# A change to a kernel

A Trainium2 kernel in raw Bass. Each change is traced through the code before it is run; then its result is given, and at the end why.

## The inputs

The reference program's inputs, by name, type and shape:

~~~text
x: float32 [8, 128, 128]
cond_1024: float32 [8, 128]
fside_Bx1x1024x16_0: float32 [8, 1, 128, 16]
L0_cond_router_W: float32 [256, 8]
L0_cond_router_bias: float32 [8]
L0_cond_w1: float32 [128, 256]
L0_cond_w3: float32 [128, 256]
L0_cond_w2: float32 [256, 128]
L0_cond_W1e: float32 [8, 128, 128]
L0_cond_W2e: float32 [8, 128, 128]
L0_ffn_router_w: float32 [8, 128]
L0_ffn_w1: float32 [128, 1536]
L0_ffn_w2: float32 [1536, 128]
L1_cond_W_z: float32 [128, 128]
L1_cond_U_z: float32 [128, 128]
L1_cond_C_z: float32 [128, 128]
L1_cond_b_z: float32 [128]
L1_cond_W_r: float32 [128, 128]
L1_cond_U_r: float32 [128, 128]
L1_cond_C_r: float32 [128, 128]
L1_cond_b_r: float32 [128]
L1_cond_W: float32 [128, 128]
L1_cond_U: float32 [128, 128]
L1_cond_C: float32 [128, 128]
L1_cond_b: float32 [128]
L1_ffn_W1: float32 [8, 128, 512]
L1_ffn_b1: float32 [8, 512]
L1_ffn_W2: float32 [8, 512, 128]
L1_ffn_b2: float32 [8, 128]
L1_ffn_gate_w: float32 [128, 8]
L1_ffn_gate_b: float32 [8]
L1_ffn_temperature: float32 []
L2_cond_W: float32 [128, 128]
L2_cond_fc_bias: float32 [128]
L2_ffn_gate_w: float32 [128, 8]
L2_ffn_gate_b: float32 [8]
L2_ffn_w1: float32 [8, 128, 512]
L2_ffn_b1: float32 [8, 512]
L2_ffn_w2: float32 [8, 512, 128]
L2_ffn_b2: float32 [8, 128]
L3_cond_Wx: float32 [128, 128]
L3_cond_Wh: float32 [128, 128]
L3_cond_b: float32 [128]
L3_ffn_P_w: float32 [64, 128]
L3_ffn_U1: float32 [12, 64]
L3_ffn_U2: float32 [12, 64]
L3_ffn_U3: float32 [12, 64]
L3_ffn_W1: float32 [12, 512, 128]
L3_ffn_W2: float32 [12, 128, 512]
L3_ffn_b2: float32 [12, 128]
~~~

## The kernel

This version passes the check below. Parts that the changes do not touch are left out, as marked.

~~~python
from contextlib import ExitStack
import concourse.bass as bass
from concourse import mybir
F32 = mybir.dt.float32
F32R = mybir.dt.float32r
ALU = mybir.AluOpType
ACT = mybir.ActivationFunctionType
AX = mybir.AxisListType
P = 128
B, T, D = 8, 128, 128
CT = 32
CHUNKS = T // CT
N = CT * B
# ... lines 14 to 17 left out
F = 512
# ... lines 19 to 26 left out
HALF = CT // 2
# ... lines 28 to 39 left out
def layer_units(stream, k, first=0, last=LU):
    return [(stream, i, k) for i in range(first, last)]
UNITS = L0_UNITS[:-HOLD] + layer_units("A", 0) + L0_UNITS[-HOLD:]
UNITS += layer_units("B", 0, 0, LU - HOLD)
for k in range(1, CHUNKS):
    UNITS += layer_units("A", k) + layer_units("B", k - 1, LU - HOLD)
    UNITS += layer_units("B", k, 0, LU - HOLD if k < CHUNKS - 1 else LU)
SLOTS = len(UNITS) + 2
AT = {u: n for n, u in enumerate(UNITS)}
A_START = AT["A", 0, 0]
C3 = AT["A", 0, CHUNKS - 1]
# ... lines 51 to 56 stand in the diff
SETS = {0: 2, 4: 2, 8: 2, 12: 1, 14: 1}
SET_ENDS = [i + 2 * experts - 1 for i, experts in SETS.items()]
SET_EXPERTS = {i + 2 * experts - 1: experts for i, experts in SETS.items()}
RNN_AGAIN = AT["B", LU - 1, CHUNKS - 2] + 4
def unit(n):
    return UNITS[n] if 0 <= n < len(UNITS) else ("", 0, 0)
def fills_y(u):
    return u[0] in "CFcf" and u[:2] != ("C", 0) or u[0] in "AB" and u[1] in SET_ENDS
DOWNS = [n for n, u in enumerate(UNITS) if fills_y(u)]
def filled_by(stream, i, k):
    return DOWNS.index(AT[stream, min(end for end in SET_ENDS if end >= i), k])
def gru_steps(n):
    if n >= A_START:
        return [n - A_START + CT] if n - A_START < (CHUNKS - 1) * CT else []
    return []
GATES = {step * 4 * (A_START - GRU_SLOT) // CT: step for step in range(CT)}
def beat(n, quarter):
    if not GRU_SLOT <= n < A_START:
# ... lines 75 to 80 stand in the diff
    if C3 <= n < C3 + CT // 2:
        return [CT + 2 * (n - C3), CT + 2 * (n - C3) + 1]
    if RNN_AGAIN <= n < len(UNITS):
        return [2 * (CT + n - RNN_AGAIN), 2 * (CT + n - RNN_AGAIN) + 1]
    return []
def rnn_place(step):
    return at((N if step // CT % 2 == 0 else 0) + step % CT * B, B)
RNN_L3 = 2 * (CT + len(UNITS) - RNN_AGAIN)
L3_SCORE, L3_DW = [C3 + i for i in (5, 13)]
W2_SLOTS = [C3 + CT // 2 + i for i in (-4, -3, -2, -1, 6, 7, 8, 9, 10, 11, 12, 13)]
# ... lines 91 to 97 left out
def x_mid(n):
    names = [(name, unit(n - lag)[2]) for name, lag, place in (
        ("c_half", 4, ("c", 2)), ("f_half", 4, ("f", 2)), ("logits_half", 5, ("c", 2)),
# ... lines 101 to 119 left out
def m_of(*name):
    return M_PRO + X.index(name)
# ... lines 122 to 126 left out
def at(start, n):
    return slice(start, start + n)
# ... lines 129 to 134 left out
        self.engine, self.sem, self.n = engine, sem, 0
# ... lines 136 to 139 left out
def adaln_ffn_program(nc, a, out):
    with ExitStack() as ctx:
        def sb(name, shape, dtype=F32, scope=ctx):
            return scope.enter_context(nc.sbuf_tensor(name, shape, dtype))
# ... lines 144 to 150 left out
        sel_pair = sb("sel_pair", [P, N], F32R)
        rank_mask = sb("rank_mask", [P, B])
        earlier = sb("earlier", [P, E3, E3])
# ... lines 154 to 169 left out
        with ExitStack() as first:
            ones_row = sb("ones_row", [1, P], scope=first)
            cond = sb("cond", [B, D], scope=first)
            cond_tok = sb("cond_tok", [D, P], scope=first)
            l3_u_in = sb("l3_u_in", [NR3 * E3, DA], scope=first)
            l3_uT = sb("l3_uT", [DA, NR3 * E3], scope=first)
            l0_rw = sb("l0_rw", [P, 2, E], scope=first)
        product = sb("product", [P, 2 * N])
        h3 = sb("h3", [P, B + T * B])
        xT = h3[:, B:]
        x3 = sb("x3", [P, T * B])
        x_in = x3[:, :].rearrange("p (b d) -> p b d", b=B)
        x1 = sb("x1", [P, T * B])
# ... lines 183 to 193 left out
        pairT = sb("pairT", [P, 3 * B])
        blend = sb("blend", [P, 4 * B])
        cand_keep = sb("cand_keep", [P, 4 * B])
        update, minus_kept = [t[:, :].rearrange("p (b four) -> p four b", four=4)[:, i, :]
                              for t, i in ((blend, 1), (cand_keep, 2))]
# ... lines 199 to 224 left out
        with ExitStack() as early:
# ... lines 226 to 236 left out
            gru_w = sb("gru_w", [P, 3, D], scope=early)
# ... lines 238 to 265 left out
        comb_x = sb("comb_x", [P, T * B // P * E])
# ... lines 267 to 275 left out
        pair_w = sb("pair_w", [P, 4 * D], F32R)
# ... lines 277 to 279 left out
        def mix_places(l, c):
            if (l, c) == (0, 0):
                places = (x3[:, 0:2 * N], 2), (x3[:, 2 * N:], 2), (l3_cmp_a[:, 0:3 * N], 3), (z1m, 1)
            elif (l, c) == (1, CHUNKS - 1):
                places = (x1[:, 0:2 * N], 2), (h_gru[:, 0:2 * N], 2), (z1m_c0[:, :], 2), (x1[:, at(2 * N, N)], 1), (flat(acc_b), 1)
            elif l == 0:
# ... lines 286 to 294 left out
        MIXES = [(0, 0)] + [m for c in range(1, CHUNKS) for m in ((1, c - 1), (0, c))] + [(1, CHUNKS - 1)]
        def mix_loads(l, c, group):
            done = [len(mix_places(*m)) for m in MIXES[:MIXES.index((l, c)) + 1]]
            return len(done) if group < 2 else sum(n - 2 for n in done)
# ... lines 299 to 302 left out
        ZR = psum("ZR")
        HH = psum("HH")
# ... lines 305 to 315 left out
        m_full, m_free = sem("m_full"), sem("m_free")
# ... lines 317 to 320 left out
        gru_zr, gru_gates, gru_rh = sem("gru_zr"), sem("gru_gates"), sem("gru_rh")
        gru_seeds = sem("gru_seeds")
        gru_hh, gru_cand, gru_h, gru_kept = sem("gru_hh"), sem("gru_cand"), sem("gru_h"), sem("gru_kept")
        l1_split, z_scaled, pre_full, l2_gelu = sem("l1_split"), sem("z_scaled"), sem("pre_full"), sem("l2_gelu")
        pair_turned = sem("pair_turned")
# ... lines 326 to 343 left out
        first_loads = [
            (cond[:, :], a["cond_1024"]),
            (rows[:, 0:E], a["L0_cond_router_bias"].unsqueeze(0)),
            (rows[:, E:2 * E], a["L1_ffn_gate_b"].unsqueeze(0)),
            (rows[:, 2 * E:3 * E], a["L2_ffn_gate_b"].unsqueeze(0)),
            (rows[:, 3 * E:], a["L1_ffn_temperature"].unsqueeze(0)),
# ... lines 350 to 352 left out
        small_loads = [
# ... lines 354 to 358 left out
            (pair_bias[:, 0:D], a["L1_cond_b_z"].unsqueeze(0).to_broadcast([40, D])),
            (pair_bias[:, D:2 * D], a["L1_cond_b_r"].unsqueeze(0).to_broadcast([40, D])),
            (pair_bias[:, 2 * D:3 * D], a["L1_cond_b"].unsqueeze(0).to_broadcast([40, D])),
            (pair_bias[:, 3 * D:], a["L2_cond_fc_bias"].unsqueeze(0).to_broadcast([40, D])),
# ... lines 363 to 375 left out
        late_loads = [(gru_w[:, g, :], a["L1_cond_W" + suffix]) for g, suffix in enumerate(("_z", "_r", ""))]
        late_loads += [(gru_u[:, g, :], a["L1_cond_U" + suffix]) for g, suffix in enumerate(("_z", "_r", ""))]
        late_loads += [
            (gate_w[:, 0, :], a["L1_ffn_gate_w"]),
            (gate_w[:, 1, :], a["L2_ffn_gate_w"]),
            (rnn_b[:, :], a["L3_cond_b"].unsqueeze(1)),
# ... lines 382 to 388 left out
        def bank_of(*name):
            return M[m_of(*name) % 2]
        block = ctx.enter_context(nc.Block())
        @block.sync
        def _(sp):
            x_by_step = a["x"].rearrange("b t d -> t b d")
            sp.dma_start(x_in[0:CT, :, :], x_by_step[0:CT, :, :]).then_inc(ld_x[0], 16)
            sp.dma_start(x_in[CT:T, :, :], x_by_step[CT:T, :, :]).then_inc(ld_x[1], 16)
# ... lines 397 to 411 left out
            for half, t in enumerate((l1_dn_first, l1_dn_last)):
# ... lines 413 to 428 left out
            def store_mix(l, c):
                done = MIXES.index((l, c)) + 1
                sp.wait_ge(mix_ready, done)
                for b in range(P // 32):
                    sp.dma_start(dmix[done - 1, :, :, at(b * 32, 32)].rearrange("i e t -> (i e) t"),
                                 mix_turned[at(b * 32, TILES * E), :]).then_inc(mix_stored, 16)
            def load_mix(l, c, pieces=range(E)):
                done = MIXES.index((l, c)) + 1
                sp.wait_ge(mix_stored, 16 * (P // 32) * done)
                e = 0
                for piece, (place, experts) in enumerate(mix_places(l, c)):
                    if piece in pieces:
                        sp.dma_start(place.rearrange("p (i n) -> p i n", i=TILES),
                                     dmix[done - 1, :, at(e, experts), :].rearrange("i e n -> i (e n)").unsqueeze(0)
                                     .to_broadcast([P, TILES, experts * P])).then_inc(mix_loaded[min(piece, 2)], 16)
                    e += experts
            def load_w2(third, first):
                for b in range(W2_LOADS):
                    sp.wait_ge(u_full, first + b)
# ... lines 448 to 450 left out
            for n in range(A_START, C3 + LU):
# ... lines 452 to 454 left out
                for l, stream in enumerate("AB"):
# ... lines 456 to 463 left out
            def load_spread(c):
# ... lines 465 to 470 left out
                sp.dma_start(l3_bc[:, :, :].rearrange("p e n -> p (e n)"),
                             dw1[c, :, :, :].rearrange("i e n -> (i e n)").unsqueeze(0).to_broadcast([P, N * E3])).then_inc(dw_loaded, 16)
# ... lines 473 to 492 left out
        def _(pool):
# ... lines 494 to 504 left out
            own(pool.memset(sel_pair[:, :].bitcast(F32), 0.0))
            pool.memset(pair_w[:, :].bitcast(F32), 0.0).then_inc(zeros, 1)
# ... lines 507 to 511 left out
            pair = sel_pair[:, :].rearrange("p (t b) -> p t b", b=B)
# ... lines 513 to 529 left out
            g = T * B // P - TILES
# ... lines 531 to 533 left out
            own(nc.gpsimd.tensor_tensor(out=least, in0=least, in1=earlier[:, 0:E, 0:E].unsqueeze(1).to_broadcast([P, g, E, E]),
# ... lines 535 to 539 left out
            pool.wait_ge(m_free, m_of("mid", 1) + 1)
            pool.wait_ge(zeros, 3)
            own(nc.gpsimd.tensor_tensor(out=pair_bias[:, 3 * D:], in0=pair_bias[:, 3 * D:], in1=cond_pair[:, :], op=ALU.add))
            own(nc.gpsimd.tensor_copy(pair_w[0:40, :], pair_bias[:, :]))
            nc.gpsimd.tensor_tensor(out=pair_w[32:40, :], in0=pair_bias[32:40, :], in1=pair_w[32:40, :],
# ... lines 545 to 575 left out
        def _(sc):
            sc.dma_start(l0_w13[:, 0, :], a["L0_cond_w1"]).then_inc(ld_w13[0], 16)
            sc.dma_start(l0_w13[:, 1, :], a["L0_cond_w3"]).then_inc(ld_w13[1], 16)
            sc.wait_ge(ident_made, 1)
            nc.scalar.activation(table[:, :], ident[:, 0:1], ACT.Tanh)
            def load_small(loads):
                for dst, src in loads:
                    sc.dma_start(dst, src).then_inc(ld_small, 16)
            sc.wait_ge(zeros, 1)
            load_small(small_loads[:9])
            def sigmoid_c():
                sc.wait_ge(m_free, M_PRO)
                nc.scalar.activation(sig_a[:, 0:T * B // P * E], score[:, 0:T * B // P * E], ACT.Sigmoid).then_inc(l0_sig, 1)
            def mid_copies(n):
                if n == MID_SLOT + 1:
                    m = bank_of("mid", 0)
                    sc.wait_ge(m_full, m_of("mid", 0) + 1)
                    sc.wait_ge(m_free, m_of("mid", 0))
                    nc.scalar.activation(l2_uT[:, :], m[:, 0:P], ACT.Copy)
                    nc.scalar.activation(l2_wT[:, :], m[:, P:2 * P], ACT.Copy).then_inc(m_free, 1)
                if n == MID_SLOT + 2:
                    m = bank_of("mid", 2)
                    sc.wait_ge(m_full, m_of("mid", 2) + 1)
                    sc.wait_ge(m_free, m_of("mid", 1) + 1)
                    nc.scalar.activation(b1T[:, :], m[:, 0:2 * E * Q], ACT.Copy)
                    nc.scalar.activation(b2T[:, :], m[:, at(2 * E * Q, 2 * E)], ACT.Copy)
                    nc.scalar.activation(l3_uT[:, :], m[0:DA, 256:256 + NR3 * E3], ACT.Copy).then_inc(m_free, 1)
                if n == MID_SLOT + 5:
                    sc.wait_ge(m_full, m_of("mid", 3) + 1)
                    sc.wait_ge(m_free, m_of("mid", 3))
                    nc.scalar.activation(pairT[:, :], bank_of("mid", 3)[:, at(64, 3 * B)], ACT.Copy).then_inc(pair_turned, 1)
                    nc.scalar.activation(l3_sT[:, :], bank_of("mid", 3)[:, 0:NR3 * E3], ACT.Copy).then_inc(m_free, 1)
            def gru_gates_of(step):
                sc.wait_ge(gru_zr, 2 * step + 1)
# ... lines 610 to 620 stand in the diff
            def rnn_step(step):
                sc.wait_ge(rnn_pre, step + 1)
                nc.scalar.activation(h3[:, at((step + 1) * B, B)], ZR[:, rnn_place(step)], ACT.Tanh,
                                     bias=rnn_b[:, 0:1]).then_inc(rnn_h, 1)
            def hidden(n):
                stream, i, k = unit(n)
                if (stream, i) == ("C", 1) or not stream:
                    return
                sc.wait_ge(u_full, n + 1)
                if (stream, i) in (("C", 0), ("c", 0)):
                    cols = slice(0, N if stream == "c" else 512)
                    nc.scalar.activation(act[:, cols], U[n % 2][:, cols], ACT.Tanh, scale=0.5).then_inc(e_full, 1)
                elif stream in "Cc":
                    nc.scalar.activation(gated[:, n % 4, :], U[n % 2][:, :], ACT.Gelu).then_inc(ga_full, 1)
                elif stream == "f":
                    if (i, k) == (0, 0):
                        sc.wait_ge(ranked_c, 1)
                    nc.scalar.activation(relu[:, (3 * k + i) % 2, :], U[n % 2][:, :], ACT.Relu).then_inc(relu_done, 1)
                elif stream == "F":
                    nc.scalar.activation(relu[:, i % 2, :], U[n % 2][:, :], ACT.Relu).then_inc(relu_done, 1)
                else:
                    for h in range(2):
                        col = (stream == "B") * E * Q + 2 * i + h
                        last = nc.scalar.activation(gated[:, n % 4, h * N:(h + 1) * N], U[n % 2][:, h * N:(h + 1) * N],
                                                    ACT.Gelu, bias=b1T[:, col:col + 1])
                    last.then_inc(ga_full, 1)
            def square_l0(n):
                stream, i, k = unit(n)
                if stream in ("F", "f"):
                    done = k * 6 + i if stream == "F" else 3 * k + i
                    sc.wait_ge(relu_done, done + 1)
                    nc.scalar.activation(gated[:, n % 4, :], relu[:, done % 2, :], ACT.Square).then_inc(ga_full, 1)
            def sigmoid_l0(n):
                if n in SIG_SLOT[:2]:
                    sc.wait_ge(m_free, m_of("logits_half", SIG_SLOT.index(n)) + 1)
                    nc.scalar.activation(sig_a[:, 0:E], score[:, 0:E], ACT.Sigmoid).then_inc(l0_sig, 1)
                elif n in SIG_SLOT:
                    sc.wait_ge(m_free, m_of("logits", SIG_SLOT.index(n) - 1) + 1)
                    nc.scalar.activation(sig_a[:, 0:TILES * E], score[:, 0:TILES * E], ACT.Sigmoid).then_inc(l0_sig, 1)
            def table_of(func):
                nc.scalar.activation(table[:, :], ident[:, 0:1], func)
            def softmax_tanh(count, n, r=R12):
                sc.wait_ge(soft_gap, count)
                nc.scalar.activation(r[1][:, 0:n], r[5][:, 0:n], ACT.Tanh, scale=0.5).then_inc(soft_tanh, 1)
            def routing(n):
                for l, stream in enumerate("AB"):
# ... lines 667 to 670 left out
            def l2_input(n):
                if unit(n - 4)[:2] == ("A", LU - 1):
                    k = unit(n - 4)[2]
                    sc.wait_ge(pre_full, k + 1)
                    nc.scalar.activation(l2_in[:, :], bank_of("zp", k)[:, 0:N], ACT.Gelu).then_inc(l2_gelu, 1)
            def scaled_first_high(j):
                sc.wait_ge(weighted_full, j + 1)
                sc.wait_ge(u_full, AT["B", 2 * j + 1, CHUNKS - 1] + 1)
                nc.scalar.activation(scaled[0][:, 2 * j:2 * j + 2, :].rearrange("p e n -> p (e n)"), l3_weighted[:, j % 2, :],
                                     ACT.Copy).then_inc(scaled_hi, 1)
            def l3_high(n):
                if n - 1 in AHEAD:
                    scaled_first_high(AHEAD.index(n - 1))
                if n in W1_SLOTS:
                    e = W1_SLOTS.index(n)
                    sc.wait_ge(w1_turned, e + 1)
                    nc.scalar.activation(l3_up[0][:, e, :], l3_up_turned[:, e, :], ACT.Copy).then_inc(w1_hi, 1)
                if n - 1 in W2_SLOTS:
                    e = W2_SLOTS.index(n - 1)
                    sc.wait_ge(w2_turned, e + 1)
                    nc.scalar.activation(l3_dn[0][:, e, :, :], l3_dn_turned[:, e, :, :], ACT.Copy).then_inc(w2_hi, 1)
            for n in range(A_START):
                for quarter in range(4):
                    gates, cand_step = beat(n, quarter)
                    if gates is not None:
# ... lines 696 to 701 stand in the diff
                    if quarter == 1 and n - 1 == SIG_LATE:
                        square_l0(n - 1)
                    if quarter == 0 and n == SIG_SLOT[3]:
                        sigmoid_l0(n)
                    if quarter == 0 and n in (GRU_SLOT - 1, GELU_AGAIN):
                        table_of(ACT.Gelu)
                    if quarter == 2 and n == SIG_LATE:
                        table_of(ACT.Sigmoid)
                    if quarter == 0:
                        mid_copies(n)
                    if quarter == 2 and n != SIG_LATE:
                        hidden(n)
                    if quarter == 3 and n == 0:
                        load_small(small_loads[9:])
                    if quarter == 3 and n == 0:
                        sigmoid_c()
                    if quarter == 3 and n not in (SIG_LATE, SIG_SLOT[3]):
# ... lines 719 to 726 stand in the diff
                    gru_gates_of(step)
                    l3_high(n - 1)
                    for early in [r for r in rnn if r < CT]:
                        rnn_step(early)
                    gru_cand_of(step)
                for step in [r for r in rnn[:1] if r >= CT]:
                    rnn_step(step)
                l2_input(n)
                hidden(n)
# ... lines 736 to 747 left out
            def scaled_high(c, j):
                sc.wait_ge(weighted_full, c * (E3 // 2) + j + 1)
                nc.scalar.activation(scaled[0][:, 2 * j:2 * j + 2, :].rearrange("p e n -> p (e n)"), weighted[:, j % 2, :],
                                     ACT.Copy).then_inc(scaled_hi, 1)
            def l3(c, step, route_next):
                for half in range(2):
# ... lines 754 to 757 left out
                    sc.wait_ge(u_full, U0_L3 + c * 2 + half + 1)
                    sc.wait_ge(y_full, Y0_L3 + c * Y_L3)
                    nc.scalar.activation(gated[:, half, :], U[half][:, :], ACT.Gelu).then_inc(l3_hid, 1)
                    sc.wait_ge(l3_hid, 2 * c + half + 1)
                    nc.scalar.activation(hid3[0][:, half, :], gated[:, half, :], ACT.Copy).then_inc(l3_hid_hi, 1)
# ... lines 763 to 770 left out
            def rnn_rest(step):
                if step < T:
# ... lines 773 to 777 left out
            sc.wait_ge(y_free, Y0_L3 + CHUNKS * Y_L3 + 1)
            for b in range(P // CT // 2, P // CT):
                sc.dma_start(out[(TILES - 1) * (P // CT) + b, T - CT:T, :],
                             acc_a[b * CT:(b + 1) * CT, TILES - 1, :]).then_inc(out_last, 16)
        @block.vector
        def _(dve):
# ... lines 784 to 795 left out
            def over(t, g, n):
                return t[:, 0:g].unsqueeze(2).to_broadcast([P, g, n])
            def by_tile(bank):
                return bank[:, 0:TILES * D].rearrange("p (i d) -> p i d", i=TILES)
            def pairs(t, g, n):
                return t[:, 0:g * n * n].rearrange("p (g a b) -> p g a b", g=g, a=n)
            def not_less(scores, g, n, least):
                s = grp(scores, g, n)
                return tt(pairs(least, g, n), s.unsqueeze(2).to_broadcast([P, g, n, n]),
                          s.unsqueeze(3).to_broadcast([P, g, n, n]), ALU.is_ge)
            def rank_compare(scores, g, n, room, parts=range(3)):
# ... lines 807 to 809 left out
                if 1 in parts:
                    own(tt(least, least, earlier[:, 0:n, 0:n].unsqueeze(1).to_broadcast([P, g, n, n]), ALU.mult))
                if 2 in parts:
                    own(tt(both, least, least.rearrange("p g a b -> p g b a"), ALU.subtract))
            def rank_mask_top(g, n, room, r=R12, parts=range(2)):
# ... lines 815 to 818 left out
                if 1 in parts:
                    own(tt(grp(mask, g, n), grp(rank, g, n), limit.unsqueeze(1).to_broadcast([P, g, n]), ALU.is_lt))
# ... lines 821 to 846 left out
            def gru_reset(step):
                h = h_of(step - 1)
                dve.wait_ge(gru_gates, 2 * step + 1)
                if step:
                    dve.wait_ge(gru_h, step)
                stt(rh[:, :], reset[:, :], 1.0, h, ALU.add, ALU.mult).then_inc(gru_rh, 1)
                dve.wait_ge(gru_gates, 2 * step + 2)
                stt(minus_kept, update, 1.0, h, ALU.subtract, ALU.mult).then_inc(gru_kept, 1)
            def gru_update(step):
                dve.wait_ge(gru_cand, step + 1)
# ... lines 857 to 868 stand in the diff
                half = step % CT == CT - 1
                if half:
                    dve.wait_ge(gru_h, step + 1)
                src = h_states[:, at(half * (N // 2), N // 2)]
                cols = at(half * (N // 2), N // 2)
                v.tensor_copy(l1_x[:, cols], src).then_inc(l1_split, 1)
            def x_part(i, steps):
                return v.tensor_copy(xT.rearrange("d (t b) -> d b t", b=B)[:, at(4 * i, 4), steps],
                                     Y[i][:, :].rearrange("d (b t) -> d b t", b=4)[:, :, steps])
            dve.wait_ge(x_turned, 1)
            v.tensor_copy(xT[:, 0:N].rearrange("d (t b) -> d b t", b=B),
                          ZR[:, 0:N].rearrange("d (b t) -> d b t", b=B)).then_inc(x_first, 1)
            for i in range(2):
                dve.wait_ge(x_turned, i + 2)
                x_part(i, at(CT, T - CT)).then_inc(x_rest, 1)
            dve.wait_ge(consts, 4)
            for first, n, chosen in ((0, E, 2), (E, E3, 3)):
                limit = limits[:, at(first, n)]
# ... lines 887 to 890 left out
            v.tensor_copy(cond_tok[:, :].rearrange("d (t b) -> d t b", b=B),
                          condT[:, :].unsqueeze(1).to_broadcast([P, P // B, B])).then_inc(set_up, 1)
            own(v.tensor_copy(bc[:, :], M[0][:, B:B + 3 * E + 1]))
            v.tensor_copy(l0f_rw[:, :], M[0][:, 64:64 + E]).then_inc(m_free, 1)
            own(v.reciprocal(inv_temp[:, :], bc[:, 3 * E:]))
            v.tensor_copy(h3[:, 0:B], condT[:, :]).then_inc(set_up, 1)
            GX = T * B // P
            SX = GX * E
            def scores_c():
                dve.wait_ge(m_full, M_PRO)
                own(v.tensor_copy(okay[:, :], M[1][:, SX:SX + E]))
                tt(grp(score, GX, E), grp(M[1], GX, E), okay[:, :].unsqueeze(1).to_broadcast([P, GX, E]), ALU.add).then_inc(m_free, 1)
            def route_c(tiles, parts):
# ... lines 904 to 907 left out
                if 0 in parts:
                    dve.wait_ge(l0_sig, 1)
                    own(tt(grp(gap, GX, E), grp(sig_a, GX, E), bc[:, 0:E].unsqueeze(1).to_broadcast([P, GX, E]), ALU.add))
# ... lines 911 to 934 left out
            def add_expert(j, pieces, part, acc, comb, first=False):
# ... lines 936 to 940 left out
                if first and part < TILES:
# ... lines 942 to 947 left out
                elif part % TILES == TILES - 1:
                    own(ins)
            def add_half(j, t, experts, part, acc, comb, first=False):
# ... lines 951 to 955 left out
                if first and part == 0:
# ... lines 957 to 975 left out
            def finish(n):
                stream, i, k = unit(n)
                done = gated_by_silu(unit(n))
                if (stream, i) in (("C", 0), ("c", 0)):
                    cols = slice(0, N if stream == "c" else 512)
                    dve.wait_ge(e_full, done)
                    stt(silu[:, cols], act[:, cols], 1.0, U[n % 2][:, cols], ALU.add, ALU.mult).then_inc(silu_done, 1)
                if (stream, i) == ("c", 0):
                    dve.wait_ge(silu_done, done)
                    stt(gated[:, n % 4, 0:N], silu[:, 0:N], 0.5, U[n % 2][:, N:], ALU.mult, ALU.mult).then_inc(gd_full, 1)
                if (stream, i) == ("C", 1):
                    dve.wait_ge(u_full, n + 1)
                    dve.wait_ge(silu_done, done)
                    stt(gated[:, n % 4, :], silu[:, :], 0.5, U[n % 2][:, :], ALU.mult, ALU.mult).then_inc(gd_full, 1)
            def add_l0(n, part):
# ... lines 991 to 1011 left out
                elif stream == "C":
                    experts = [(c, t, k * TILES + t, 2 * (i - 2) + e2) for c, e2, t in PAIR]
                    add_expert(j, experts, part, acc_a, comb_x)
                elif i < 2:
                    add_expert(j, [(c, t, t, 2 * i + e2) for c, e2, t in PAIR], part, acc_b, comb_f[k % 2], i == 0)
                elif part < TILES:
                    add_expert(j, [(t * D, t, t, 2 + i) for t in range(TILES)], part, acc_b, comb_f[k % 2])
            def taken(*name):
                dve.wait_ge(m_full, m_of(*name) + 1)
                return bank_of(*name)
            def later_set_up():
                m = taken("mid", 1)
                dve.wait_ge(m_free, m_of("mid", 0) + 1)
                tt(pair_bias[:, 0:3 * D], pair_bias[:, 0:3 * D], m[0:40, 0:3 * D], ALU.add).then_inc(m_free, 1)
            def take_sums(n):
# ... lines 1027 to 1030 left out
                if (stream, i, k) == ("c", 2, 1):
                    dve.wait_ge(m_free, m_of("mid", 2) + 1)
                if (stream, i, k) == ("f", 2, 0):
                    dve.wait_ge(m_free, m_of("mid", 3) + 1)
                if (stream, i) == ("c", 2):
                    ts(c0[0][:, half], taken("c_half", k)[:, 0:P], 1.0 / 3.0, ALU.mult).then_inc(m_free, 1)
                if (stream, i) == ("f", 2):
                    tt(x1[:, half], xT[:, half], taken("f_half", k)[:, 0:P], ALU.add).then_inc(m_free, 1)
                if (stream, i) == ("C", 5):
                    ts(c0[k % 2][:, :], taken("c", k)[:, 0:N], 1.0 / 3.0, ALU.mult).then_inc(m_free, 1)
                if (stream, i) == ("F", 5):
                    tt(x1[:, at(k * N, N)], xT[:, at(k * N, N)], taken("f", k)[:, 0:N], ALU.add).then_inc(m_free, 1)
                stream, i, k = unit(n - 5)
                if (stream, i) == ("C", 5):
                    v.tensor_copy(score[:, 0:S], taken("logits", k)[:, 0:S]).then_inc(m_free, 1)
                if (stream, i) == ("c", 2):
                    v.tensor_copy(score[:, 0:E], taken("logits_half", k)[:, 0:E]).then_inc(m_free, 1)
# ... lines 1048 to 1069 left out
            def route_f_quarter(n, quarter):
                for i, slot in enumerate(SIG_SLOT):
                    place = 4 * (n - slot - 1) + quarter - 1
# ... lines 1073 to 1084 left out
            def weigh(n):
                stream, i, k = unit(n)
                l, j, first = int(stream == "B"), DOWNS.index(n), i // 2 + 1 - SET_EXPERTS[i]
                if first <= 4:
                    dve.wait_ge(mix_loaded[first // 2], 16 * mix_loads(l, k, first // 2))
                dve.wait_ge(y_full, j + 1)
                for e in range(SET_EXPERTS[i]):
                    by_tile = [t[:, at(e * N, N)].rearrange("p (i t) -> p i t", i=TILES) for t in (product, Y[j % 2])]
                    last = stt(by_tile[0], by_tile[1], b2T[:, at(l * E + first + e, 1)],
                               mix_of(l, k, first + e, 1)[:, 0, :, :], ALU.add, ALU.mult)
                last.then_inc(y_free, 1)
                dve.wait_ge(y_free, j + 1)
            def add_weighed(n, part):
                stream, i, k = unit(n)
                l, x = int(stream == "B"), chunk_of(x1, k)
# ... lines 1100 to 1117 left out
            def routing_scores(l, k):
                bank = taken(f"logits{l}", k)
                tt(grp(score, TILES, E), grp(bank, TILES, E),
                   bc[:, (1 + l) * E:(2 + l) * E].unsqueeze(1).to_broadcast([P, TILES, E]), ALU.add).then_inc(m_free, 1)
                dve.wait_ge(m_free, m_of(f"logits{l}", k) + 1)
# ... lines 1123 to 1125 left out
            def layer_sums(n):
                stream, i, k = unit(n - 3)
                if (stream, i) == ("A", LU - 1):
                    tt(z1m[:, :].rearrange("p (t b) -> p t b", b=B), taken("zp", k)[:, N:].rearrange("p (t b) -> p t b", b=B),
                       rank_mask[:, 0:B].unsqueeze(1).to_broadcast([P, CT, B]), ALU.mult).then_inc(z_scaled, 1)
                stream, i, k = unit(n - 4)
                if (stream, i) == ("A", LU - 1):
                    dve.wait_ge(l2_gelu, k + 1)
                    v.tensor_copy(l2_x[:, :], l2_in[:, :]).then_inc(m_free, 1)
            def turn_weights(weights, turned, on_groups):
                own(v.transpose(turned[:, :, :].rearrange("p i t -> p (i t)"), weights.rearrange("p i t -> p (i t)")))
                return tt(on_groups[:, :].rearrange("p (i b t) -> p i b t", i=TILES, t=32),
                          turned[:, :, :].unsqueeze(2).to_broadcast([P, TILES, P // 32, 32]),
                          group_mask[:, :].unsqueeze(1).unsqueeze(3).to_broadcast([P, TILES, P // 32, 32]), ALU.mult)
            def turn_mix(l, k):
                done = MIXES.index((l, k))
                dve.wait_ge(comb_ready, routed(l, k))
                if done:
                    dve.wait_ge(mix_stored, 16 * (P // 32) * done)
                v.transpose(mix_turned[:, :], mix[:, :]).then_inc(mix_ready, 1)
            def routing(n):
                for l, stream in enumerate("AB"):
# ... lines 1148 to 1174 left out
            def l3_scores(idx, bank):
                dve.wait_ge(m_full, idx + 1)
                v.tensor_copy(R3[0][:, :], bank[:, 0:GR * E3]).then_inc(m_free, 1)
                dve.wait_ge(m_free, idx + 1)
# ... lines 1179 to 1186 left out
            def taken_late(n):
                if n == L3_SCORE:
                    l3_scores(m_of("score", 0), bank_of("score", 0))
# ... lines 1190 to 1193 left out
            def twice(x):
                return x.rearrange("p (i t) -> p i t", i=TILES).unsqueeze(1).to_broadcast([P, 2, TILES, P])
# ... lines 1196 to 1227 left out
            for n in range(A_START):
                for quarter in range(4):
                    gates, cand_step = beat(n, quarter)
# ... lines 1231 to 1235 left out
                    if quarter == 0:
# ... lines 1237 to 1242 left out
                    route_f_quarter(n, quarter)
                    if quarter == 2:
                        take_sums(n)
                    if n != 3:
                        add_l0(n - 3, quarter)
                    if quarter == 3 and REST_C + 2 <= n < REST_C + 6:
                        route_c(range(TILES, GX), (n - REST_C,))
            for n in range(A_START, SLOTS):
                steps = gru_steps(n)
# ... lines 1252 to 1278 left out
            def l3_scale(c, j):
                done = c * (E3 // 2) + j
                if j == 0:
                    dve.wait_ge(dw_loaded, 16 * (c + 1))
                dve.wait_ge(scaled_all, done - 1 - E3 // 2 + len(POOL_FIRST))
# ... lines 1284 to 1287 left out
            def l3(c, route_next):
# ... lines 1289 to 1304 left out
                v.tensor_copy(acc_a[:, :, :], by_tile(M[0])).then_inc(m_free, 1)
                dve.wait_ge(m_free, sums + 1)
# ... lines 1307 to 1309 left out
                for j, (i, e0, count) in enumerate(down_groups(c)):
# ... lines 1311 to 1328 left out
        def _(pe):
# ... lines 1330 to 1334 left out
            def use_columns(columns):
                nonlocal width
                width = columns
            def tmm(out, lhsT, rhs, start=True, stop=True, shared=False):
                cols = lhsT.shape[-1]
                if width == whole:
                    return mm(out, lhsT, rhs, start, stop, shared)
                for col in range(0, cols, width):
                    part = at(col, min(width, cols - col))
                    last = mm(out[part, :], lhsT[:, part], rhs, start, stop, shared)
                return last
# ... lines 1346 to 1349 left out
            def mm3(out, lhsT, rhs, first, last, shared=False):
                mm(out, lhsT[0], rhs[0], first, False, shared)
# ... lines 1352 to 1355 left out
            def wait_m(idx):
                pe.wait_ge(m_free, idx - 1)
            def transpose_tiles(bank, acc):
                for i in range(TILES):
                    last = turn(bank[:, i * P:(i + 1) * P], acc[:, i, :])
                last.then_inc(m_full, 1)
            def keep_busy(products):
                for _ in range(products):
                    mm(HH[:, 0:P], ident[:, :], ident[:, :])
# ... lines 1365 to 1367 left out
            for b in range(B):
                last = nc.tensor.transpose(ZR[:, at(b * CT, CT)], x_in[0:CT, b, :], ident[0:CT, 0:CT])
            last.then_inc(x_turned, 1)
            keep_busy(4)
            def turn_rest():
                pe.wait_ge(ld_x[1], 16)
                for i in range(2):
                    for b in range(4):
                        last = nc.tensor.transpose(Y[i][:, b * T:(b + 1) * T], x_in[:, 4 * i + b, :], ident[:, :])
                    last.then_inc(x_turned, 1)
            def router_c():
# ... lines 1379 to 1384 left out
                rows_again = [l0_rw[:, half, :].unsqueeze(1).to_broadcast([P, P // E, E]) for half in range(2)]
                for i in range(T * B // P):
                    tmm(M[1][:, at(i * E, P)], xT[:, i * P:(i + 1) * P], rows_again[0])
                pe.wait_ge(set_up, 1)
                last = tmm(M[1][:, at(T * B // P * E, P)], cond_tok[:, :], rows_again[1])
                last.then_inc(m_full, 1)
            def bank(*name):
                wait_m(m_of(*name))
                return bank_of(*name)
            def later_set_up():
                pe.wait_ge(ld_small, 16 * SMALL)
                m = bank("mid", 0)
                turn(m[:, 0:P], l2_v[:, :])
                turn(m[:, P:2 * P], l2_w_in[:, :]).then_inc(m_full, 1)
                m = bank("mid", 1)
                pe.wait_ge(set_up, 2)
                tmm(m[0:40, 0:3 * D], cond_tok[:, 0:40], gru_c[:, :]).then_inc(m_full, 1)
            def address_set_up():
                m = bank("mid", 2)
                tmm(m[:, 0:2 * E * Q + 2 * E], b1_in[:, :], ident[0:2 * E * Q + 2 * E, 0:2 * E * Q + 2 * E])
                tmm(m[0:DA, 256:256 + NR3 * E3], l3_u_in[:, :], ident[0:NR3 * E3, 0:NR3 * E3]).then_inc(m_full, 1)
            def score_set_up():
                pe.wait_ge(m_free, m_of("mid", 2) + 1)
                m = bank("mid", 3)
                tmm(m[:, 0:NR3 * E3], l3_p_in[:, :], l3_uT[:, :])
                pe.wait_ge(pair_ready, 1)
# ... lines 1411 to 1421 stand in the diff
                    pe.wait_ge(gru_gates, 2 * T)
                if c == 2:
                    pe.wait_ge(rnn_h, 2 * CT)
                if c == 3:
                    pe.wait_ge(rnn_h, 3 * CT)
                pe.wait_ge(summed[1], c + 1)
                product(ZR[:, at(N if c % 2 == 0 else 0, N)], rnn_w[:, 0, :], x3[:, at(c * N, N)], c % 2 == 1, False, True)
            def rnn_step(step, product):
                if step:
# ... lines 1431 to 1460 stand in the diff
                    pe.wait_ge(silu_done, gated_by_silu(unit(n)))
                elif (stream, i) in (("C", 1), ("c", 0)):
                    pe.wait_ge(gd_full, gated_by_silu(unit(n)))
                else:
                    pe.wait_ge(ga_full, made_by_act(n))
            def project(n, halves=(0, 1)):
                stream, i, k = unit(n)
                if not stream:
                    return
                if 0 in halves:
                    project_waits(n)
                for h in halves:
                    u = U[n % 2][:, h * N:(h + 1) * N]
                    if stream in "AB":
                        cols = at((2 * i + h) % Q * P, P)
                        last = tmm(u, up[stream == "B"][:, i // 2, cols], (l1_x, l2_x)[stream == "B"][:, :])
                    elif stream == "F":
                        last = tmm(u, l0f_up[:, at((2 * i + h) * P, P)], c0[k % 2][:, :])
                    elif stream in "cf":
                        for j in (2 * h, 2 * h + 1):
                            if stream == "f":
                                w = l0f_up[:, at((4 * i + j) * P, P)]
                            else:
                                w = l0_up[:, 4 * (i - 1) + j, :] if i else l0_w13[:, h, at(j % 2 * P, P)]
                            last = tmm(U[n % 2][:, at(j * P, P)], w, (xT if stream == "c" else c0[0])[:, at(k * P, P)])
                    else:
                        w = l0_w13[:, i, h * P:(h + 1) * P] if i < 2 else l0_up[:, 2 * (i - 2) + h, :]
                        last = tmm(u, w, xT[:, k * N:(k + 1) * N])
                if 1 in halves:
                    last.then_inc(u_full, 1)
            def project_waits(n):
# ... lines 1492 to 1500 left out
                if (stream, i) == ("f", 0):
                    pe.wait_ge(m_free, m_of("c_half", k) + 1)
                if (stream, i) == ("F", 0):
                    pe.wait_ge(m_free, m_of("c", k) + 1)
                if (stream, i) == ("A", 0):
                    pe.wait_ge(l1_split, 2 * (k + 1))
                if (stream, i) == ("B", 0):
                    pe.wait_ge(m_free, m_of("zp", k) + 1)
# ... lines 1509 to 1532 left out
            def down(n, halves=(0, 1)):
# ... lines 1534 to 1550 left out
                if stream in "cf":
                    for part in halves:
                        for q in (2 * part, 2 * part + 1):
# ... lines 1554 to 1557 left out
                            elif stream == "c":
                                last = tmm(y[:, at(q * D, D)], hid, l0_dn[:, 4 * (i - 1) + q, :])
                            elif i == 0:
# ... lines 1561 to 1566 left out
                for t in halves:
                    for h in range(2):
# ... lines 1569 to 1571 left out
                        elif stream == "C":
                            last = tmm(y[:, (2 * t + h) * D:(2 * t + h + 1) * D], hid, l0_dn[:, 2 * (i - 2) + h, :])
                        elif i < 2:
# ... lines 1575 to 1579 left out
            def logits(n):
# ... lines 1581 to 1583 left out
                if stream == "A":
                    pe.wait_ge(gru_h, (k + 1) * CT)
                    m, x = bank("logits0", k), h_states
                else:
                    pe.wait_ge(m_free, m_of("zp", k) + 1)
                    m, x = bank("logits1", k), l2_in
                for t, xt in enumerate(tiles(x)):
                    last = tmm(m[:, t * E:(t + 1) * E], xt, gate_w[:, int(stream == "B"), :])
                last.then_inc(m_full, 1)
            def sums_l0(n):
                stream, i, k = unit(n - 4)
                if (stream, i) == ("C", 5):
                    pe.wait_ge(y_free, DOWNS.index(n - 4) + 1)
                    transpose_tiles(bank("c", k), acc_a)
                if (stream, i) == ("F", 5):
                    pe.wait_ge(y_free, DOWNS.index(n - 4) + 1)
                    transpose_tiles(bank("f", k), acc_b)
                if (stream, i) in (("c", 2), ("f", 2)):
                    pe.wait_ge(y_free, DOWNS.index(n - 4) + 1)
                    turn(bank(stream + "_half", k)[:, 0:P], (acc_a if stream == "c" else acc_b)[:, k, :]).then_inc(m_full, 1)
                stream, i, k = unit(n - 5)
                if (stream, i) == ("c", 2):
                    pe.wait_ge(m_free, m_of("c_half", k) + 1)
                    tmm(bank("logits_half", k)[:, 0:E], c0[0][:, at(k * P, P)], l0f_rw[:, :]).then_inc(m_full, 1)
                if (stream, i) == ("C", 5):
                    pe.wait_ge(m_free, m_of("c", k) + 1)
                    m = bank("logits", k)
                    for t, x in enumerate(tiles(c0[k % 2])):
# ... lines 1612 to 1618 left out
            def l2_inner(n):
                if unit(n - 3)[:2] == ("A", LU - 1):
                    k = unit(n - 3)[2]
                    m, x = bank("zp", k), x1[:, at(k * N, N)]
                    tmm(m[:, 0:N], pair_w[:, 3 * D:].bitcast(F32), sel_pair[:, :].bitcast(F32), True, False, True)
# ... lines 1624 to 1628 left out
            def l3_scores(c, idx, bank, product):
                pe.wait_ge(l3_ready, 2 * c + 1)
                wait_m(idx)
                for i in range(TILES):
                    last = product(bank[:, i * NR3 * E3:(i + 1) * NR3 * E3], l3_in[:, i * P:(i + 1) * P], l3_sT[:, :])
                last.then_inc(m_full, 1)
            def l3_first(n):
                if n == L3_SCORE:
                    l3_scores(0, m_of("score", 0), bank_of("score", 0), tmm)
            for n in range(A_START):
                if n == GRU_SLOT:
                    use_columns(tiled)
                for quarter in range(4):
                    gates, cand_step = beat(n, quarter)
# ... lines 1643 to 1646 left out
                    if quarter < 2:
                        project(n, (quarter,))
                    else:
                        if quarter == 2:
                            sums_l0(n)
                        down(n - 2, (quarter - 2,))
                if n == 0:
                    turn_rest()
                    router_c()
                if n == MID_SLOT:
                    later_set_up()
                if n == MID_SLOT + 1:
                    address_set_up()
                if n == MID_SLOT + 4:
# ... lines 1661 to 1685 stand in the diff
                l2_inner(n)
                l3_first(n)
            def l3(c, step, route_next):
                m0, y0 = M0_L3 + c * M_L3, Y0_L3 + c * Y_L3
                for n, (e, q) in enumerate(L3_UPS, 1):
                    if e % 2 == q == 0:
                        if c:
                            pe.wait_ge(scaled_all, (c - 1) * (E3 // 2) + len(POOL_FIRST) + e // 2 + 1)
                        else:
                            pe.wait_ge(*low_of(e // 2))
# ... lines 1696 to 1713 left out
                for j, (i, e0, count) in enumerate(down_groups(c)):
# ... lines 1715 to 1733 left out
            def rnn_rest(step):
                if step < T:
                    if step == T - CT:
                        rnn_inputs(CHUNKS - 1, mm)
# ... lines 1738 to 1749 left out
def kernel(**inputs):
# ... lines 1751 to 1759 left out
    out = nc.dram_tensor("out_dram", (B, T, D), F32, kind="ExternalOutput").ap()
# ... lines 1761 to 1763 left out
~~~

## The check

Each version is built for the chip and then run in the instruction-level simulator with its race detector on. The run must end, and the outputs must be finite and agree with the reference within bounds. A version can fail by a data race, a semaphore race, a deadlock, NaN or inf, wrong values, a read of memory that it has not written, or a refusal by the build. The simulator fills memory that was never written with NaN and refuses most reads of bytes that still belong to an earlier tile.

## Change 1, to the kernel above

~~~diff
--- before.py
+++ after.py
@@ -51,6 +51,7 @@
 SIG_SLOT = [AT["c", 2, t] + 5 for t in range(2)] + [AT["C", 5, k] + 5 for k in range(1, CHUNKS)]
 SIG_SLOT[3] = AT["C", 5, CHUNKS - 1] + 1
 SIG_LATE = SIG_SLOT[2]
+GELU_LAST = SIG_SLOT[4] + 1
 GELU_AGAIN = AT["F", 5, 1]
 W1_LOAD_SLOTS = [AT["A", 0, k] + after for k in (1, 2) for after in (-4, -1, 8, 11, 14, 17)]
 W1_SLOTS = [AT[stream, i, k] for k in (1, 2) for stream, i in zip("AAABBB", (7, 10, 13, 6, 7, 10))]
@@ -75,6 +76,9 @@
         return None, None
     g = 4 * (n - GRU_SLOT) + quarter
     return GATES.get(g), GATES.get(g - 2)
+PIECES = T // HALF
+SEEDED = {HALF * (p - 1) + 1: p for p in range(2, PIECES)}
+INPUTS = {HALF * (p - 1) + (9 if p == 1 else 5) + i: (p, g) for p in range(1, PIECES) for i, g in enumerate((1, 0, 2))}
 def rnn_steps(n):
     if C3 - CT <= n < C3:
         return [n - (C3 - CT)]
@@ -610,11 +614,11 @@
                 nc.scalar.activation(reset[:, :], HH[:, at(step % CT * B, B)], ACT.Tanh, scale=0.5).then_inc(gru_gates, 1)
                 sc.wait_ge(gru_zr, 2 * step + 2)
                 nc.scalar.activation(update, ZR[:, at(step % CT * B, B)], ACT.Tanh, scale=0.5).then_inc(gru_gates, 1)
-                if step % CT == CT - 1 and step < T - 1:
+                if step in SEEDED:
                     sc.wait_ge(pair_turned, 1)
-                    sc.wait_ge(gru_gates, 2 * step + 2)
-                    nc.scalar.activation(ZR[:, 0:N].rearrange("p (t b) -> p t b", b=B),
-                                         pairT[:, 0:B].unsqueeze(1).to_broadcast([P, CT, B]), ACT.Copy).then_inc(gru_seeds, 1)
+                    sc.wait_ge(gru_gates, 2 * step)
+                    nc.scalar.activation(ZR[:, at(SEEDED[step] % 2 * P, P)].rearrange("p (t b) -> p t b", b=B),
+                                         pairT[:, 0:B].unsqueeze(1).to_broadcast([P, HALF, B]), ACT.Copy).then_inc(gru_seeds, 1)
             def gru_cand_of(step):
                 sc.wait_ge(gru_hh, step + 1)
                 nc.scalar.activation(cand_twice, HH[:, at(N + step % CT * B, B)].unsqueeze(2).to_broadcast([P, B, 2]), ACT.Tanh).then_inc(gru_cand, 1)
@@ -696,6 +700,8 @@
                         gru_gates_of(gates)
                     if cand_step is not None:
                         gru_cand_of(cand_step)
+                    if quarter == 2 and n == GELU_LAST:
+                        table_of(ACT.Gelu)
                     if quarter == 0 and n - 1 == SIG_LATE:
                         sigmoid_l0(n - 1)
                         hidden(n - 1)
@@ -719,8 +725,6 @@
                         sigmoid_l0(n)
                     if quarter == 3 and n != SIG_LATE:
                         square_l0(n)
-                    if quarter == 3 and n == A_START - 1:
-                        table_of(ACT.Gelu)
             for n in range(A_START, SLOTS):
                 steps, rnn = gru_steps(n), rnn_steps(n)
                 for step in steps:
@@ -857,12 +861,11 @@
                 dve.wait_ge(gru_kept, step + 1)
                 v.tensor_tensor_scan(out=h_gru[:, at(step % CT * 4 * B, 4 * B)], data0=blend[:, :], data1=cand_keep[:, :],
                                      initial=0.0, op0=ALU.mult, op1=ALU.add).then_inc(gru_h, 1)
-                if step % CT == CT - 1 and step < T - 1:
-                    dve.wait_ge(pair_turned, 1)
-                    for g in range(2):
-                        last = v.tensor_copy(HH[:, at(g * N, N)].rearrange("p (t b) -> p t b", b=B),
-                                             pairT[:, at((1 + g) * B, B)].unsqueeze(1).to_broadcast([P, CT, B]))
-                    last.then_inc(gru_seeds, 1)
+                for g in range(2):
+                    if step - g in SEEDED:
+                        dve.wait_ge(pair_turned, 1)
+                        v.tensor_copy(HH[:, at(g * N + SEEDED[step - g] % 2 * P, P)].rearrange("p (t b) -> p t b", b=B),
+                                      pairT[:, at((1 + g) * B, B)].unsqueeze(1).to_broadcast([P, HALF, B])).then_inc(gru_seeds, 1)
             def split_l1(step):
                 if step % CT not in (CT // 2 + 4, CT - 1):
                     return
@@ -1411,11 +1414,16 @@
                 for g in range(3):
                     last = tmm(m[:, at(64 + g * B, B)], pair_w[:, g * D:(g + 1) * D].bitcast(F32), sel_pair[:, 0:B].bitcast(F32))
                 last.then_inc(m_full, 1)
-            def gru_inputs(chunk, first, columns, start):
-                for g, bank in ((0, ZR[:, at(first, columns)]), (1, HH[:, at(first, columns)]), (2, HH[:, at(N + first, columns)])):
-                    if chunk == 0:
-                        tmm(bank, pair_w[:, g * D:(g + 1) * D].bitcast(F32), sel_pair[:, 0:columns].bitcast(F32), start and g != 2, False, True)
-                    tmm(bank, gru_w[:, g, :], x1[:, at(chunk * N + first, columns)], False, False, True)
+            def gru_inputs(piece, g):
+                first = piece % 2 * P
+                bank = (ZR[:, at(first, P)], HH[:, at(first, P)], HH[:, at(N + first, P)])[g]
+                if piece < 2:
+                    pe.wait_ge(m_free, m_of("f_half", piece) + 1)
+                    tmm(bank, pair_w[:, g * D:(g + 1) * D].bitcast(F32), sel_pair[:, 0:P].bitcast(F32), piece == 0 and g != 2, False, True)
+                else:
+                    pe.wait_ge(m_free, m_of("f", piece // 2) + 1)
+                    pe.wait_ge(gru_seeds, 3 * (piece - 1))
+                tmm(bank, gru_w[:, g, :], x1[:, at(piece * P, P)], False, False, True)
             def rnn_inputs(c, product):
                 if c == 1:
                     pe.wait_ge(rnn_h, CT)
@@ -1431,30 +1439,29 @@
                     pe.wait_ge(rnn_h, step)
                 product(ZR[:, rnn_place(step)], rnn_w[:, 1, :], h3[:, at(step * B, B)], False, False, True).then_inc(rnn_pre, 1)
             def rnn_early(step):
-                if step == 0:
-                    rnn_inputs(0, tmm)
                 rnn_step(step, tmm)
             def gru_gates_of(step):
                 if step == 0:
                     pe.wait_ge(gru_scaled, 1)
                     pe.wait_ge(pair_ready, 1)
+                    gru_inputs(0, 1)
+                    gru_inputs(0, 0)
                 else:
                     pe.wait_ge(gru_h, step)
-                if step < CT and step % HALF == 0:
-                    pe.wait_ge(m_free, m_of("f_half", step // HALF) + 1)
-                    gru_inputs(0, step * B, P, step == 0)
-                elif step % CT == 0:
-                    pe.wait_ge(m_free, m_of("f", step // CT) + 1)
-                    pe.wait_ge(gru_seeds, 2 * (step // CT))
-                    gru_inputs(step // CT, 0, N, False)
                 h = h_states[:, at((step - 1) % CT * B, B)]
                 for g in (1, 0):
                     if g == 0 and step >= T - CT:
                         rnn_early(step - (T - CT))
                     tmm((ZR, HH)[g][:, at(step % CT * B, B)], gru_u[:, g, :], h, False, False, True).then_inc(gru_zr, 1)
+                if step == 0:
+                    gru_inputs(0, 2)
             def gru_cand_of(step):
                 pe.wait_ge(gru_rh, step + 1)
                 tmm(HH[:, at(N + step % CT * B, B)], gru_u[:, 2, :], rh[:, :], False, False, True).then_inc(gru_hh, 1)
+                if step in INPUTS:
+                    gru_inputs(*INPUTS[step])
+                if step == T - CT - 2:
+                    rnn_inputs(0, tmm)
             def wait_hidden(n):
                 stream, i, k = unit(n)
                 if (stream, i) == ("C", 0):
@@ -1661,25 +1668,25 @@
                     score_set_up()
             for n in range(A_START, SLOTS):
                 rnn = rnn_steps(n)
-                seeded = [step for step in gru_steps(n) if step % CT == 0]
-                if seeded:
-                    project(n)
+                first = [step for step in gru_steps(n) if step % CT == 0]
                 for step in gru_steps(n):
                     gru_gates_of(step)
                 logits(n)
-                if seeded:
+                if first:
                     down(n - 2)
                 else:
                     project(n)
                 for step in gru_steps(n):
                     gru_cand_of(step)
+                if first:
+                    project(n)
                 for step in [step for step in rnn[:1] if step >= CT]:
                     if step % CT == 0:
                         rnn_inputs(step // CT, tmm)
                     rnn_step(step, tmm)
                 sums_l0(n)
                 l2_pre(n)
-                if not seeded:
+                if not first:
                     down(n - 2)
                 for step in rnn[1:]:
                     rnn_step(step, tmm)
~~~

### Trace

1. The hunks, in order.
- Constants: GELU_LAST. Then PIECES, SEEDED and INPUTS for pieces of HALF steps.
- ACT `gru_gates_of`: the ZR seed now covers P columns, at steps in SEEDED, behind `gru_gates >= 2*step`.
- ACT slots: `table_of(ACT.Gelu)` moves to GELU_LAST.
- DVE `gru_update`: the two HH seeds move to steps s and s+1, each incrementing gru_seeds.
- PE `gru_inputs(piece, g)`: one gate at a time, touching ZR and HH, m_free, gru_seeds and x1.
- PE `gru_gates_of` and `gru_cand_of`: inputs for piece 0 at step 0, later ones after candidates, and `rnn_inputs(0, tmm)` after step 94.
- PE slots: `project` and `down` are reordered around first steps.

2. Numbers. P = 128 columns is 16 steps of B = 8, and PIECES = 8. SEEDED = {17:2, 33:3, 49:4, 65:5, 81:6, 97:7}. INPUTS has 9, 10, 11 for piece 1 with g = 1, 0, 2; then 21 to 23 for piece 2, 37 to 39 for piece 3, and so on to 101 to 103 for piece 7. Piece p sits at `p % 2 * P`, so steps 16p to 16p+15 read columns `step % 32 * 8`, which is the same half. The addresses agree.

3. Are the old columns free when the seed lands? At step 17 ACT overwrites ZR[0:128], read last by the update of step 15. `sc.wait_ge(gru_gates, 34)` covers both gates through step 16. DVE at step 17 overwrites HH[0:128], read last by the reset of step 15, and its own wait on gru_cand of step 17 is later than that. At step 18 it overwrites HH[256:384], read last by the candidate of step 15. By address this closes.

4. Can gru_seeds be met by the wrong increments? Piece 2 gets ACT at 17, DVE at 17 and DVE at 18, which is 3. The wait at step 21 is `3 * (piece - 1)` = 3. The next increments are at 33, which depend on PE work after that wait. Piece 7 waits for 18, and six seeded pieces give 18. No race here.

5. Written-bits. Piece 0 runs `gru_inputs(0, 1)` with start true on HH, then `gru_inputs(0, 0)` with start true on ZR. `gru_inputs(0, 2)` has start false on HH columns 256 to 383. Those bits were cleared by the HH start, so its first product overwrites and the second adds. Piece 1 has start false on clear columns, so it overwrites and then adds. Pieces from 2 on find set bits and add to the seeds. The values come out right.

6. Is HH free when piece 0, g = 2 is written? At step 0 PE issues `tmm((ZR, HH)[g]...)` with g = 1 and increments gru_zr to 1, then g = 0 to 2, then `gru_inputs(0, 2)` writes HH[256:384]. ACT reads `HH[:, at(step % CT * B, B)]` for the reset gate as soon as `gru_zr` reaches 1. No wait on PE stands between its g = 1 product and `gru_inputs(0, 2)` that names gru_gates. The waits in between are only the m_free wait inside `gru_inputs`, already satisfied for `f_half` 0. So an ACT read and a PE write of bank HH, on the same quadrants, have no order. The Trainium skill's PSUM page says that two engines on one bank and quadrant at once raise PSUM_COLLISION even at disjoint columns. In the old code g = 2 was written before the first gru_zr increment.

7. The same question for later pieces. At step 9 `gru_cand_of` issues the HH candidate product, `.then_inc(gru_hh, 1)`, and then `gru_inputs(1, 1)` at once writes HH[128:256]. ACT waits for `gru_hh` = 10 and reads HH[256 + 72 ...]. The only PE waits between are on m_free, a bank of another kind. Unordered again. At step 11 g = 2 does the same on HH, and at steps 21 and 23 the gru_seeds wait is already met and does not order the candidate read.

8. ZR at step 10: g = 0 writes ZR[0:256]'s second half after the candidate product. That product waited for `gru_rh >= 11`, which follows only `gru_gates >= 21`, the reset gate. The ACT update read of ZR counts as gate 22, and PE has not waited for it. `rnn_inputs(0, tmm)` at step 94 also writes ZR after the candidate; its printed wait is on summed[1], which is no printed order on the update read.

9. DVE seeds. At step 17 the scan increments gru_h to 18 and only then does `v.tensor_copy(HH[...])` follow. PE at step 18 waits `gru_h >= 18` and writes HH for g = 1, with no gru_seeds wait until step 21. So a DVE write and a PE write share bank HH without order. Step 18's g = 1 seed against step 19's product is the same. In the old code PE waited for gru_seeds before touching HH.

10. ACT's ZR seed at step 17: the candidate activation comes after it on ACT, and PE's next ZR product at step 18 waits for gru_h, which follows gru_cand. ScalarE's queue is strict FIFO, and the printed code itself lets a later increment cover an earlier activation. This one closes.

11. Does the passing code keep the banks apart elsewhere? `rnn_inputs` for c = 1 writes ZR[0:256] but waits `rnn_h >= CT`, though chunk 0 reads columns 256 and up. That wait serves the bank rather than the address. Old input products after step 0 stood after the gru_h wait, with ZR and HH quiet. The changed code leaves that discipline.

12. Deadlock. Piece 1 waits for `f_half` 1 at step 9 rather than 16, and piece 2 waits for "f" 1 at step 21 rather than 32. Whether those transposes come earlier on PE depends on L0_UNITS and GRU_SLOT, which are left out. The slot reordering after A_START puts `project(n)` behind the candidate in first slots. The candidate needs only ACT gates and DVE rh. In the printed ACT slot body the gates and the candidate precede `hidden(n)`, so that closes.

13. The tables: `table_of(ACT.Gelu)` only writes the scratch `table`, so moving it changes no result. `rnn_inputs` at step 94 writes ZR[256:512] with start false on clear bits, well before RNN step 0 at GRU step 96.

14. Weighing. Addresses, seed counts and written-bits all hold. What is left is bank sharing with no order. The first is at step 0 (PE writing HH while ACT reads the reset gate), then steps 9 to 11, then the DVE seeds from step 17. The missing order exists on every schedule, and the engines are released by the same increment, so overlap is close to sure. A deadlock from the earlier m_free waits is only possible and would come later than step 0. The forecast is a PSUM bank conflict reported as a race.

Verdict before the run: it fails with a data race (chance of passing: 22 in 100).

### Result

The version failed with a data race.

~~~text
PsumBankConflict: PSUM bank conflict (core 0): Activation READ(HH) and the earlier PE WRITE(HH) both use PSUM bank 7, partitions 0-31, and nothing orders them: the earlier instruction is PE instruction #177 and engine Activation is only synchronized with PE instructions through #168.
Prior Instruction I-5275 :  PE Matmult out=[dt.float32@HH_set+256:[[512, 32], [1, 128]]] in=[dt.float32@x1_set:[[1024, 128], [1, 128]], dt.float32@gru_w_set+256:[[384, 128], [1, 32]]] start_tensor_calc=False stop_tensor_calc=False tile_size=(128, 32) tile_position=(0, 0) 
Current Instruction I-599 : ACT Activation wait:S[gru_zr]>=1 out=[dt.float32@reset_set:[[8, 128], [1, 8]]] in=[dt.float32@HH_set:[[512, 128], [1, 8]], 0, 0.5, 0] func=ActivationFunctionType.Tanh  update:S[gru_gates]++1
~~~

## Trying a fix

Step 6 found it: PE #177 is the x1 product of `gru_inputs(0, 2)`; Activation's reset read at `gru_zr>=1` knows PE only through #168. PE needs `gru_gates` there. Steps 7 and 8 need `gru_cand`; step 9's HH seeds belong before the scan that releases PE.

~~~diff
--- before.py
+++ after.py
@@ -860,6 +860,4 @@
                 dve.wait_ge(gru_cand, step + 1)
                 dve.wait_ge(gru_kept, step + 1)
-                v.tensor_tensor_scan(out=h_gru[:, at(step % CT * 4 * B, 4 * B)], data0=blend[:, :], data1=cand_keep[:, :],
-                                     initial=0.0, op0=ALU.mult, op1=ALU.add).then_inc(gru_h, 1)
                 for g in range(2):
                     if step - g in SEEDED:
@@ -867,4 +865,6 @@
                         v.tensor_copy(HH[:, at(g * N + SEEDED[step - g] % 2 * P, P)].rearrange("p (t b) -> p t b", b=B),
                                       pairT[:, at((1 + g) * B, B)].unsqueeze(1).to_broadcast([P, HALF, B])).then_inc(gru_seeds, 1)
+                v.tensor_tensor_scan(out=h_gru[:, at(step % CT * 4 * B, 4 * B)], data0=blend[:, :], data1=cand_keep[:, :],
+                                     initial=0.0, op0=ALU.mult, op1=ALU.add).then_inc(gru_h, 1)
             def split_l1(step):
                 if step % CT not in (CT // 2 + 4, CT - 1):
@@ -1455,8 +1455,11 @@
                     tmm((ZR, HH)[g][:, at(step % CT * B, B)], gru_u[:, g, :], h, False, False, True).then_inc(gru_zr, 1)
                 if step == 0:
+                    pe.wait_ge(gru_gates, 1)
                     gru_inputs(0, 2)
             def gru_cand_of(step):
                 pe.wait_ge(gru_rh, step + 1)
                 tmm(HH[:, at(N + step % CT * B, B)], gru_u[:, 2, :], rh[:, :], False, False, True).then_inc(gru_hh, 1)
+                if step in INPUTS or step == T - CT - 2:
+                    pe.wait_ge(gru_cand, step + 1)
                 if step in INPUTS:
                     gru_inputs(*INPUTS[step])
~~~

After `gru_cand` of a step, Activation has finished with ZR and HH, the early RNN read included, so PE's pieces and `rnn_inputs` meet quiet banks. DVE's seeds fall between `gru_cand` and `gru_h`, when nobody else uses HH. All counts stay. The new PE waits depend only on work already issued in the printed order. The left-out slot order, or the earlier `m_free` waits, could still deadlock; that is the smaller likelihood. Chance of passing: 77 in 100.

The patched version passed the check.

The run confirms the order at step 0 and that no deadlock or wrong value follows in the check; the patched version was not run on a chip. It cures the fault. It gives up some overlap: the step 0 `g = 2` input waits for the reset read, later inputs wait for the candidate activation, and the scan follows the seeds at seeded steps. The `gru_cand` waits and the seed move are not proven singly. For the ZR writes of trace step 8, at steps 10 and 94, a wait for `gru_gates` at `2 * step + 2` would already order the update read, so `gru_cand` is more than those two need.

## Why change 1 failed

The rule that decides the case is in the message and on the Trainium skill's PSUM page: two engines on one bank and quadrant need an order even at disjoint columns. Before the change, the inputs of piece 0 came before the first `gru_zr` increment at step 0, so PE's queue order put them ahead of the read that this increment releases.

A chip would be harmed where the accesses overlap: the page reports `PSUM_COLLISION` and mostly wrong data for colliding reads (not run).

The trace in hindsight. Step 6 decided it, naming the pair before the run. The failing run settles step 6 only; it stopped before the pairs of steps 7, 8 and 9. The patched version orders those too, by `gru_cand` waits and by seeding HH before the scan, but no run shows them failing by themselves.

Step 10 closed the ZR seed on ACT's queue order, and the patched version leaves that place as it was and passes. The seeds on DVE now rest on the same kind of order: the scan's `gru_h` increment covers the copies before it. Step 12's worry about earlier `m_free` waits rested on left-out lines; the waits stand at steps 9 and 21 in the patched version, which ran to the end. Step 14 is wrong that the engines are released by the same increment: at step 0 the `gru_zr` increment releases ACT only, and PE goes on without waiting for it.

To carry over. When an access to PSUM is moved past a semaphore increment that releases another engine's access to the same bank and quadrant, check that a wait or a chain of waits still orders the two, even where the columns are disjoint.
